# Moving the x·Wᵀ projection to the start, splitting the first row block's scaling between ScalarE and VectorE, and finishing the first two tiles one after the other

A Trainium2 kernel in raw Bass, reviewed for correctness before it was run.

## The reference

~~~python
import numpy as np
import jax
import jax.numpy as jnp
def _softmax(x, axis=-1):
    return jax.nn.softmax(x, axis=axis)
def _gelu(x):
    return jax.nn.gelu(x, approximate=True)
def _silu(x):
    return jax.nn.silu(x)
def _sigmoid(x):
    return jax.nn.sigmoid(x)
def _layernorm(x, axis=-1, eps=1e-05):
    m = jnp.mean(x, axis=axis, keepdims=True)
    v = jnp.var(x, axis=axis, keepdims=True)
    return (x - m) / jnp.sqrt(v + eps)
def _scatter_add(tgt, idx, src, axis=0):
    return tgt.at[idx].add(src)
def _segment_sum(src, seg, n):
    return jax.ops.segment_sum(src, seg, n)
kernel_name = 'mk_adj_resnorm_d1_adj_r2_083a4a'
def setup_inputs(seed: int=0):
    np.random.seed(seed)
    _w = jnp.asarray
    def _rec_inputs():
        import jax
        import jax.numpy as jnp
        _gk = jax.random.key(seed)
        x = -0.001547 + 1.001 * jax.random.normal(jax.random.fold_in(_gk, 1), (1354, 64), jnp.float32)
        _w = (1.0 + jnp.arange(1354, dtype=jnp.float32)) ** (-0.5)
        _w = _w / _w.mean()
        _pij = jnp.clip(0.0014771 * _w[:, None] * _w[None, :], 0.0, 1.0)
        _a = jax.random.uniform(jax.random.fold_in(_gk, 2), (1354, 1354)) < _pij
        _a = jnp.logical_or(_a, jnp.eye(1354, dtype=bool))
        _af = _a.astype(jnp.float32)
        _af = _af * jax.random.uniform(jax.random.fold_in(_gk, 3), (1354, 1354), jnp.float32, 0.05, 1)
        adj = _af
        return (x, adj)
    x, adj = _rec_inputs()
    def _L0_gnn_setup():
        import jax, jax.numpy as jnp
        import numpy as np
        def _laplacian(A):
            d = jnp.sum(A, axis=-1)
            dinv = 1.0 / jnp.sqrt(d)
            return A * dinv[:, None] * dinv[None, :]
        def _poly(A, theta):
            t = jax.nn.sigmoid(theta)
            N = A.shape[-1]
            P = jnp.eye(N, dtype=A.dtype)
            seg = P
            for i in range(theta.shape[0]):
                seg = seg @ A
                P = P + seg * t[i]
            return P
        key = jax.random.key(seed)
        k1, k2, k3, k4 = jax.random.split(key, 4)
        N, DIN, DOUT, K_CHEB = (2048, 64, 64, 2)
        return {'x': jax.random.normal(k1, (N, DIN), dtype=jnp.float32), 'A': jax.random.uniform(k2, (N, N), dtype=jnp.float32), 'theta': jax.random.normal(k3, (K_CHEB,), dtype=jnp.float32), 'W': jax.random.normal(k4, (DOUT, DIN), dtype=jnp.float32) / np.float32(np.sqrt(DIN)), 'b': jnp.zeros((DOUT,), dtype=jnp.float32), 'k': 4}
    _L0_gnn_all = _L0_gnn_setup()
    _L0_gnn_in = {k: v for k, v in _L0_gnn_all.items() if k in ('theta', 'W', 'b')}
    del _L0_gnn_all
    return {'x': x, 'adj': adj, 'L0_gnn_theta': _L0_gnn_in['theta'], 'L0_gnn_W': _L0_gnn_in['W'], 'L0_gnn_b': _L0_gnn_in['b']}
def reference(x, adj, L0_gnn_theta, L0_gnn_W, L0_gnn_b):
    import jax
    import jax.numpy as jnp
    def _L0_gnn_ref(x, A, theta, W, b, k):
        import jax, jax.numpy as jnp
        import numpy as np
        def _laplacian(A):
            d = jnp.sum(A, axis=-1)
            dinv = 1.0 / jnp.sqrt(d)
            return A * dinv[:, None] * dinv[None, :]
        def _poly(A, theta):
            t = jax.nn.sigmoid(theta)
            N = A.shape[-1]
            P = jnp.eye(N, dtype=A.dtype)
            seg = P
            for i in range(theta.shape[0]):
                seg = seg @ A
                P = P + seg * t[i]
            return P
        S = _laplacian(A)
        S = _poly(S, theta)
        S = _laplacian(S)
        rank = jnp.argsort(jnp.argsort(-S, axis=-1), axis=-1)
        mask = jnp.where(rank < k, jnp.float32(1.0), jnp.float32(0.0))
        S = S * mask
        x = S @ x
        return x @ W.T + b
    x = _layernorm(x + _L0_gnn_ref(x, adj, L0_gnn_theta, L0_gnn_W, L0_gnn_b, 4), axis=-1)
    return x
_drawn_inputs = setup_inputs
def setup_inputs(seed=0):
    import zlib
    import numpy as np
    out = dict(_drawn_inputs(seed))
    spreads = {'L0_gnn_b': (0.0, 0.1)}
    factors = {'L0_gnn_theta': 64.0}
    for name, (base, spread) in spreads.items():
        noise = np.random.default_rng([zlib.crc32(name.encode()), seed]).standard_normal(out[name].shape)
        drawn = base * np.exp(spread * noise) if base else spread * noise
        out[name] = jnp.asarray(drawn.astype(out[name].dtype))
    for name, factor in factors.items():
        out[name] = (out[name] * factor).astype(out[name].dtype)
    return out
~~~

## The kernel before

This version passed the check below.

~~~python
import concourse.bass as bass
import concourse.mybir as mybir
from contextlib import ExitStack
def program(nc, x, adj, adj_tail, adj_t, x_t, w_t, theta, bias, consts, out):
    f32, f32r, u32 = mybir.dt.float32, mybir.dt.float32r, mybir.dt.uint32
    ALU = mybir.AluOpType
    ACT = mybir.ActivationFunctionType
    AX = mybir.AxisListType
    N, C = x.shape
    TOP = 4
    EPS = 1e-5
    T = (N + 127) // 128
    LAST = N - 128 * (T - 1)
    KW = T - 1
    X, Y = KW, KW + 1
    K = KW + 2
    LO_FROM = {X: 64, Y: 96}
    NPAD = 128 * T
    BANK = 512
    CHUNKS = [(c, min(BANK, N - c)) for c in range(0, N, BANK)]
    SET = BANK * len(CHUNKS)
    LAST_CHUNKS = [(N - BANK, BANK), (N - 2 * BANK, BANK), (0, N - 2 * BANK)]
    RING = 4
    LOADS = K + T + T - RING
    QS = 4
    GS = 3
    DIAGS = 128 + 2 * LAST
    HEAD = 6
    def rows(t):
        return 128 if t < T - 1 else LAST
    with ExitStack() as ctx:
        def sb(name, shape, dt=f32):
            return ctx.enter_context(nc.sbuf_tensor(name, shape, dt))
        def sem(name):
            return ctx.enter_context(nc.semaphore(name))
        b_hi = sb("b_hi", [128, K, N], f32r)
        b_lo = sb("b_lo", [128, KW, N], f32r)
        at_raw = sb("at_raw", [128, 2, K, 128])
        at_hi = sb("at_hi", [128, 2, K, 128], f32r)
        at_lo = sb("at_lo", [128, 2, KW, 128], f32r)
        a_ring = sb("a_ring", [128, RING, N])
        q = sb("q", [128, QS, N])
        row_vec = sb("row_vec", [128, N])
        const_sb = sb("const_sb", [128, DIAGS + 2])
        h = sb("h", [128, T, C])
        picked = sb("picked", [128, GS, TOP, C])
        top = sb("top", [128, T, 8])
        top_at = sb("top_at", [128, T, 8], u32)
        coef = sb("coef", [128, T, TOP])
        t_gate = sb("t_gate", [128, 2])
        rowsum = sb("rowsum", [128, K])
        rinv_k = sb("rinv_k", [128, K])
        b_scale = sb("b_scale", [128, K])
        degree = sb("degree", [128, T])
        rinv = sb("rinv", [128, T])
        d = sb("d", [128, T])
        dot = sb("dot", [128, T])
        u = sb("u", [128, T])
        deg2 = sb("deg2", [128, T])
        e = sb("e", [128, T])
        work = sb("work", [128, 4, T])
        to_rows = sb("to_rows", [128, 32])
        in_rows = sb("in_rows", [128, 32])
        stats = sb("stats", [128, 6])
        mean_var = sb("mean_var", [128, T, 2])
        eps = sb("eps", [128, 1])
        std = sb("std", [128, T])
        rstd = sb("rstd", [128, T])
        part_top = sb("part_top", [128, 8 * len(LAST_CHUNKS)])
        ident = const_sb[:, 0:128]
        tail_mask = const_sb[:, DIAGS:DIAGS + 2]
        xt_sb = row_vec[0:C, :]
        wt_sb = q[0:C, 3, T * C:(T + 1) * C]
        bias_sb = q[:, 1, C:2 * C]
        th_sb = q[:, 1, 2 * C:2 * C + 2]
        t0_diags = q[:, 2, 0:DIAGS]
        t0_diag = [q[:, 2, 0:128]] * KW + [q[:, 2, 128:128 + LAST], q[:, 2, 128 + LAST:128 + 2 * LAST]]
        diag = q[:, 2, 512:768].rearrange("p (b i) -> p b i", b=2)
        y_sb = q[:, 3, 0:T * C]
        ps = ctx.enter_context(nc.psum_tensor("ps", [128, 8 * BANK], f32))
        y_ps = ps[:, 2 * SET:2 * SET + T * C]
        unread = picked[:, :, :, :].rearrange("p s j c -> p (s j c)").bitcast(mybir.dt.bfloat16)[:, 0:N]
        y_dram = nc.dram_tensor("y_dram", [N, C], f32, kind="Internal").ap()
        vec_dram = [nc.dram_tensor(f"vec{i}_dram", [NPAD], f32, kind="Internal").ap() for i in range(3)]
        a_in = [sem(f"a_in{i}") for i in range(RING)]
        pair_in = [sem(f"pair_in{k}") for k in range(K)]
        at_in = [sem(f"at_in{i}") for i in range(2)]
        th_in, bias_in, x_in, xw_in, const_in = (
            sem("th_in"), sem("bias_in"), sem("x_in"), sem("xw_in"), sem("const_in"))
        y_mm, y_copied, y_out = sem("y_mm"), sem("y_copied"), sem("y_out")
        gate_ready, cleared, t0_ready, h_init = sem("gate_ready"), sem("cleared"), sem("t0_ready"), sem("h_init")
        rs_ready, rinv_ready, scale_ready = sem("rs_ready"), sem("rinv_ready"), sem("scale_ready")
        bh_full, bl_full, diag_sum, bh_ready, b_ready = (
            sem("bh_full"), sem("bl_full"), sem("diag_sum"), sem("bh_ready"), sem("b_ready"))
        pair_hi = [sem(f"pair_hi{r}") for r in range(2)]
        pair_lo = [sem(f"pair_lo{r}") for r in range(2)]
        masked = sem("masked")
        hi_head, hi_tail = sem("hi_head"), sem("hi_tail")
        lo_head, lo_tail = sem("lo_head"), sem("lo_tail")
        steps_done = sem("steps_done")
        degree_ready = sem("degree_ready")
        sqrt_ready, newton, vec_ready, turned, vec_out, vec_in = (
            sem("sqrt_ready"), sem("newton"), sem("vec_ready"), sem("turned"), sem("vec_out"), sem("vec_in"))
        a_used, dots_done, summed = sem("a_used"), sem("dots_done"), sem("summed")
        tile_done, evacuated, chunk_done = sem("tile_done"), sem("evacuated"), sem("chunk_done")
        scaled, diag_added, maxed, ranked, coef_ready, parts = (
            sem("scaled"), sem("diag_added"), sem("maxed"), sem("ranked"), sem("coef_ready"), sem("parts"))
        gathered = [sem(f"gathered{i}") for i in range(GS)]
        last_picked = [sem(f"last_picked{j}") for j in range(TOP)]
        mixed, h_stats, h_moments = sem("mixed"), sem("h_stats"), sem("h_moments")
        std_ready, rstd_ready, normed, stored = sem("std_ready"), sem("rstd_ready"), sem("normed"), sem("stored")
        block = ctx.enter_context(nc.Block())
        def diag_cols(k):
            cols = slice(k * 128, k * 128 + 128) if k < KW else slice(KW * 128, N)
            return cols, cols.stop - cols.start
        def ring_slot(n):
            return n % RING if n < K + T else (K + T - 1 - (n - K - T)) % RING
        def lows(k):
            return k + 1 if k < KW else k
        @block.sync
        def _(sp):
            def load_a(n):
                if n >= K + T:
                    sp.wait_ge(a_used, T + 1 + n - K - T)
                elif n >= K + RING:
                    sp.wait_ge(a_used, n - K - RING + 1)
                elif n >= RING:
                    sp.wait_ge(bl_full, n - RING + 1)
                if n >= K:
                    k = n - K if n < K + T else LOADS - 1 - n
                    src = adj[k * 128:k * 128 + rows(k), :]
                elif n >= KW:
                    src = adj_tail[(n - KW) * 128:(n - KW + 1) * 128, :]
                else:
                    src = adj[n * 128:(n + 1) * 128, :]
                s = ring_slot(n)
                sp.dma_start(a_ring[0:src.shape[0], s, :], src).then_inc(a_in[s], 16)
            def load_pair(m, k):
                if m:
                    sp.wait_ge(pair_hi[0], k + 1)
                    sp.wait_ge(pair_lo[0], lows(k))
                sp.dma_start(at_raw[:, :, k, :], adj_t[m:m + 2, :, k, :].rearrange("b p i -> p b i")
                             ).then_inc(pair_in[k], 16)
            def load_at(m):
                sp.wait_ge(lo_tail, m - 3)
                sp.dma_start(at_raw[:, m % 2, :, :], adj_t[m]).then_inc(at_in[m % 2], 16)
            def spread(i):
                sp.wait_ge(turned, i + 1)
                for g in range(4):
                    sp.dma_start(vec_dram[i].rearrange("(t g c) -> g t c", g=4, c=32)[g],
                                 in_rows[32 * g:32 * g + T, :]).then_inc(vec_out, 16)
                sp.wait_ge(vec_out, 64 * (i + 1))
                if i:
                    sp.wait_ge(dots_done, i)
                else:
                    sp.wait_ge(y_mm, 1)
                sp.dma_start(row_vec[:, :], vec_dram[i][0:N].partition_broadcast(128)).then_inc(vec_in, 16)
            for k in range(K + RING):
                load_a(k)
                if k == 0:
                    sp.dma_start(th_sb, theta.partition_broadcast(128)).then_inc(th_in, 16)
                if k < K:
                    load_pair(0, k)
                if k == 0:
                    sp.dma_start(const_sb[:, :], consts).then_inc(const_in, 16)
                if k >= RING:
                    load_pair(2, k - RING)
            spread(0)
            for n in range(K + RING, K + T):
                load_a(n)
            load_at(4)
            load_at(5)
            spread(1)
            for n in range(K + T, LOADS):
                load_a(n)
            spread(2)
            for m in range(6, T):
                load_at(m)
            sp.wait_ge(normed, T - 1)
            sp.dma_start(out[0:(T - 1) * 128, :].rearrange("(t p) c -> p t c", p=128),
                         h[:, 0:T - 1, :]).then_inc(stored, 16)
            sp.wait_ge(normed, T)
            sp.dma_start(out[(T - 1) * 128:N, :], h[0:LAST, T - 1, :]).then_inc(stored, 16)
            sp.wait_ge(stored, 32)
        @block.scalar
        def _(act):
            def row_sum(k):
                act.wait_ge(a_in[k % RING], 16 * (k // RING + 1))
                nc.scalar.activation(b_hi[:, k, :], a_ring[:, k % RING, :], ACT.Copy,
                                     accum_out=rowsum[:, k:k + 1]).then_inc(rs_ready, 1)
            act.wait_ge(th_in, 16)
            nc.scalar.activation(t_gate[:, :], th_sb, ACT.Sigmoid).then_inc(gate_ready, 1)
            row_sum(0)
            for k in range(K):
                if 0 < k < K - 1:
                    row_sum(k + 1)
                act.wait_ge(scale_ready, k + 1)
                act.wait_ge(rs_ready, k + 1)
                nc.scalar.activation(b_hi[:, k, :], a_ring[:, k % RING, :], ACT.Copy,
                                     scale=b_scale[:, k:k + 1]).then_inc(bh_full, 1)
                if k == 0:
                    row_sum(1)
            def root(i):
                act.wait_ge(vec_ready, 3 * i + 1)
                nc.scalar.activation(work[:, 0, :], rinv[:, :], ACT.Sqrt).then_inc(sqrt_ready, 1)
            root(0)
            for m in range(T - 1):
                b = m % 2
                act.wait_ge(tile_done, m + 1)
                if m == 0:
                    act.wait_ge(newton, 4)
                if m == 1:
                    act.wait_ge(h_init, 1)
                if m == 3:
                    act.wait_ge(y_out, 32)
                if m >= QS:
                    act.wait_ge(ranked, m - QS + 1)
                nc.scalar.activation(q[:, m % QS, :], ps[:, b * SET:b * SET + N], ACT.Copy,
                                     scale=d[:, m:m + 1]).then_inc(evacuated, 1)
                if m == 3:
                    root(1)
                if 4 <= m + 2 < T:
                    act.wait_ge(at_in[b], 16 * (m // 2))
                    nc.scalar.activation(at_hi[:, b, 0:HEAD, :], at_raw[:, b, 0:HEAD, :], ACT.Copy).then_inc(hi_head, 1)
                    nc.scalar.activation(at_hi[:, b, HEAD:K, :], at_raw[:, b, HEAD:K, :], ACT.Copy).then_inc(hi_tail, 1)
            act.wait_ge(h_moments, T - 1)
            nc.scalar.activation(std[:, 0:T - 1], mean_var[:, 0:T - 1, 1], ACT.Sqrt, bias=eps[:, :]).then_inc(std_ready, 1)
            act.wait_ge(h_moments, T)
            nc.scalar.activation(std[0:LAST, T - 1:T], mean_var[0:LAST, T - 1, 1:2], ACT.Sqrt,
                                 bias=eps[0:LAST, :]).then_inc(std_ready, 1)
        @block.tensor
        def _(pe):
            def products(k):
                return [(at_hi, b_hi), (at_hi, b_lo), (at_lo, b_hi)] if k < KW else [(at_hi, b_hi)]
            def product(b, w, k, n, base, chunks=CHUNKS):
                left, right = products(k)[n]
                for c, cw in chunks:
                    mm = nc.tensor.matmul(ps[0:w, base + c:base + c + cw], left[:, b, k, 0:w],
                                          right[:, k, c:c + cw], start=(k == 0 and n == 0), stop=(k == K - 1))
                return mm
            def step(b, w, k, base, chunks=CHUNKS):
                for n in range(len(products(k))):
                    mm = product(b, w, k, n, base, chunks)
                return mm
            for k in range(K):
                pe.wait_ge(pair_hi[0], k + 1)
                if k < KW:
                    pe.wait_ge(bh_ready, k + 1)
                else:
                    pe.wait_ge(b_ready, k + 1)
                    pe.wait_ge(pair_lo[0], lows(k))
                for n in range(len(products(k))):
                    if n == 1:
                        pe.wait_ge(b_ready, k + 1)
                        pe.wait_ge(pair_lo[0], k + 1)
                    for m in range(2):
                        mm = product(m, 128, k, n, m * SET)
                        if k == K - 1:
                            mm.then_inc(tile_done, 1)
                if k < K - 1:
                    mm.then_inc(steps_done, 1)
            pe.wait_ge(xw_in, 32)
            for m in range(T):
                mm = nc.tensor.matmul(y_ps[0:rows(m), m * C:(m + 1) * C], xt_sb[:, m * 128:m * 128 + rows(m)],
                                      wt_sb, start=True, stop=True)
            mm.then_inc(y_mm, 1)
            with pe.Fori(0, (T - 3) // 2) as i:
                for b in range(2):
                    pe.wait_ge(evacuated, 2 * i + (b + 1))
                    for k in range(K):
                        if k == 0:
                            pe.wait_ge(lo_head, 2 * i + (b + 1))
                        if k == HEAD:
                            pe.wait_ge(lo_tail, 2 * i + (b + 1))
                        mm = step(b, 128, k, b * SET)
                    mm.then_inc(tile_done, 1)
            pe.wait_ge(evacuated, T - 2)
            pe.wait_ge(lo_tail, T - 2)
            for n, (c, cw) in enumerate(LAST_CHUNKS):
                for k in range(K):
                    mm = step(0, LAST, k, n * BANK - c, [(c, cw)])
                mm.then_inc(chunk_done, 1)
        @block.vector
        def _(dve):
            nc.vector.memset(eps[:, :], EPS)
            nc.vector.memset(dot[:, :], 1.0)
            nc.vector.memset(to_rows[:, :], 0.0).then_inc(cleared, 1)
            def inverse_of(k):
                dve.wait_ge(rs_ready, k + 1)
                nc.vector.reciprocal(rinv_k[:, k:k + 1], rowsum[:, k:k + 1]).then_inc(rinv_ready, 1)
            def scale_of(k):
                dve.wait_ge(rinv_ready, k + 1)
                nc.vector.tensor_tensor(b_scale[:, k:k + 1], rinv_k[:, k:k + 1], t_gate[:, 1:2],
                                        ALU.mult).then_inc(scale_ready, 1)
            def pair_high(r, k):
                dve.wait_ge(pair_in[k], 16 * (r + 1))
                if r:
                    if k < K - 1:
                        dve.wait_ge(steps_done, k + 1)
                    else:
                        dve.wait_ge(tile_done, 2)
                nc.vector.tensor_copy(at_hi[:, :, k, :], at_raw[:, :, k, :]).then_inc(pair_hi[r], 1)
            def diagonal(k):
                cols, w = diag_cols(k)
                dve.wait_ge(scale_ready, k + 1)
                if k >= 2:
                    dve.wait_ge(b_ready, k - 1)
                nc.vector.scalar_tensor_tensor(diag[:, k % 2, 0:w], a_ring[:, k % RING, cols], b_scale[:, k:k + 1],
                                               t0_diag[k], ALU.mult, ALU.add).then_inc(diag_sum, 1)
            def diagonal_high(k):
                cols, w = diag_cols(k)
                dve.wait_ge(diag_sum, k + 1)
                nc.vector.tensor_copy(b_hi[:, k, cols], diag[:, k % 2, 0:w]).then_inc(bh_ready, 1)
            inverse_of(0)
            dve.wait_ge(const_in, 16)
            dve.wait_ge(gate_ready, 1)
            nc.vector.tensor_scalar(t0_diags, const_sb[:, 0:DIAGS], t_gate[:, 0:1], None, ALU.mult).then_inc(t0_ready, 1)
            scale_of(0)
            pair_high(0, 0)
            dve.wait_ge(t0_ready, 1)
            diagonal(0)
            for k in range(K):
                cols, w = diag_cols(k)
                p = slice(LO_FROM.get(k, 0), 128)
                if 0 < k < K - 1:
                    inverse_of(k + 1)
                dve.wait_ge(bh_full, k + 1)
                if k < KW:
                    diagonal_high(k)
                if 0 < k < K - 1:
                    scale_of(k + 1)
                if k < KW:
                    dve.wait_ge(bh_ready, k + 1)
                lo = b_lo[:, k, :] if k < KW else b_hi[LO_FROM[k]:, k, :]
                nc.vector.scalar_tensor_tensor(lo, a_ring[p, k % RING, :], b_scale[p, k:k + 1],
                                               b_hi[p, k, :].bitcast(f32), ALU.mult, ALU.subtract).then_inc(bl_full, 1)
                if k == 0:
                    inverse_of(1)
                    scale_of(1)
                if k + 1 < K:
                    pair_high(0, k + 1)
                dve.wait_ge(bl_full, k + 1)
                if k >= KW:
                    diagonal_high(k)
                if k + 1 < K:
                    diagonal(k + 1)
                dve.wait_ge(bh_ready, k + 1)
                lo = b_lo[:, k, cols] if k < KW else b_hi[p, k, cols]
                nc.vector.tensor_tensor(lo, diag[p, k % 2, 0:w], b_hi[p, k, cols].bitcast(f32),
                                        ALU.subtract).then_inc(b_ready, 1)
                if k >= RING:
                    pair_high(1, k - RING)
            nc.vector.tensor_copy(degree[:, :], rowsum[:, 0:T]).then_inc(degree_ready, 1)
            dve.wait_ge(degree_ready, 1)
            nc.vector.tensor_copy(degree[64:LAST, T - 1:T], rowsum[64:LAST, Y:Y + 1]).then_inc(degree_ready, 1)
            dve.wait_ge(degree_ready, 2)
            def inverse_root(i, degrees, result):
                nc.vector.reciprocal(rinv[:, :], degrees).then_inc(vec_ready, 1)
                dve.wait_ge(sqrt_ready, i + 1)
                nc.vector.tensor_tensor(work[:, 1, :], work[:, 0, :], work[:, 0, :], ALU.mult).then_inc(newton, 1)
                dve.wait_ge(newton, 4 * i + 1)
                nc.vector.tensor_tensor(work[:, 2, :], work[:, 1, :], degrees, ALU.mult).then_inc(newton, 1)
                dve.wait_ge(newton, 4 * i + 2)
                nc.vector.tensor_scalar(work[:, 3, :], work[:, 2, :], -0.5, 1.5, ALU.mult, ALU.add).then_inc(newton, 1)
                dve.wait_ge(newton, 4 * i + 3)
                nc.vector.tensor_tensor(result, work[:, 3, :], work[:, 0, :], ALU.mult).then_inc(newton, 1)
                dve.wait_ge(newton, 4 * i + 4)
            def turn(i, vector_copied):
                vector_copied.then_inc(vec_ready, 1)
                dve.wait_ge(vec_ready, [2, 3, 5][i])
                if i:
                    dve.wait_ge(vec_out, 64 * i)
                nc.vector.transpose(in_rows[:, :], to_rows[:, :]).then_inc(turned, 1)
            def dots(i):
                dve.wait_ge(vec_in, 16 * (i + 1))
                for k in range(T):
                    if i == 0:
                        n, t = K + k, k
                    else:
                        n, t = (K + T - 1 - k if k < RING else K + T + k - RING), T - 1 - k
                    p = rows(t)
                    s = ring_slot(n)
                    dve.wait_ge(a_in[s], 16 * sum(ring_slot(j) == s for j in range(n + 1)))
                    if k or i:
                        dve.wait_ge(a_used, T * i + k)
                    nc.vector.scalar_tensor_tensor(unread[0:p, :], a_ring[0:p, s, :], 1.0,
                                                   row_vec[0:p, :], ALU.mult, ALU.mult,
                                                   accum_out=dot[0:p, t:t + 1]).then_inc(a_used, 1)
                dve.wait_ge(a_used, T * (i + 1))
            dve.wait_ge(cleared, 1)
            inverse_root(0, degree[:, :], d[:, :])
            turn(0, nc.vector.tensor_copy(to_rows[:, 0:T], d[:, :]))
            dve.wait_ge(x_in, 32)
            dve.wait_ge(bias_in, 16)
            nc.vector.tensor_tensor(h[:, 0:T - 1, :], h[:, 0:T - 1, :],
                                    bias_sb.unsqueeze(1).broadcast_to([128, T - 1, C]), ALU.add)
            nc.vector.tensor_tensor(h[0:LAST, T - 1, :], h[0:LAST, T - 1, :], bias_sb[0:LAST, :],
                                    ALU.add).then_inc(h_init, 1)
            for k in range(K - RING, K):
                pair_high(1, k)
            dve.wait_ge(y_mm, 1)
            nc.vector.tensor_copy(y_sb[:, 0:(T - 1) * C], y_ps[:, 0:(T - 1) * C])
            nc.vector.tensor_copy(y_sb[0:LAST, (T - 1) * C:], y_ps[0:LAST, (T - 1) * C:]).then_inc(y_copied, 1)
            dots(0)
            nc.vector.tensor_tensor(u[:, :], dot[:, :], rinv[:, :], ALU.mult).then_inc(dots_done, 1)
            dve.wait_ge(dots_done, 1)
            nc.vector.tensor_scalar(work[:, 1, :], u[:, :], t_gate[:, 1:2], None, ALU.mult).then_inc(summed, 1)
            dve.wait_ge(summed, 1)
            turn(1, nc.vector.scalar_tensor_tensor(to_rows[:, 0:T], d[:, :], t_gate[:, 0:1], work[:, 1, :],
                                                   ALU.mult, ALU.add))
            dots(1)
            nc.vector.tensor_tensor(deg2[:, :], dot[:, :], d[:, :], ALU.mult).then_inc(dots_done, 1)
            dve.wait_ge(dots_done, 2)
            nc.vector.tensor_scalar(deg2[:, :], deg2[:, :], 1.0, None, ALU.add).then_inc(summed, 1)
            dve.wait_ge(summed, 2)
            inverse_root(1, deg2[:, :], e[:, :])
            turn(2, nc.vector.tensor_tensor(to_rows[:, 0:T], d[:, :], e[:, :], ALU.mult))
            dve.wait_ge(vec_in, 48)
            def add_diagonal(m, after):
                p = rows(m)
                mm = slice(m * 128, m * 128 + p)
                dve.wait_ge(scaled, after)
                nc.vector.scalar_tensor_tensor(q[0:p, m % QS, mm], ident[0:p, 0:p], e[0:p, m:m + 1],
                                               q[0:p, m % QS, mm], ALU.mult, ALU.add).then_inc(diag_added, 1)
                dve.wait_ge(diag_added, m + 1)
            def locate(m):
                p = rows(m)
                dve.wait_ge(maxed, m + 1)
                nc.vector.max_index(top_at[0:p, m, :], top[0:p, m, :], q[0:p, m % QS, :]).then_inc(ranked, 1)
                nc.vector.tensor_scalar(coef[0:p, m, :], top[0:p, m, 0:TOP], e[0:p, m:m + 1], None,
                                        ALU.mult).then_inc(coef_ready, 1)
            def rank(m):
                s = q[:, m % QS, :]
                dve.wait_ge(evacuated, m + 1)
                nc.vector.tensor_tensor(s, s, row_vec[:, :], ALU.mult).then_inc(scaled, 1)
                add_diagonal(m, m + 1)
                nc.vector.max(top[:, m, :], s).then_inc(maxed, 1)
                locate(m)
            def rank_part(n):
                m, p = T - 1, LAST
                c, cw = LAST_CHUNKS[n]
                s = q[0:p, m % QS, c:c + cw]
                dve.wait_ge(chunk_done, n + 1)
                nc.vector.scalar_tensor_tensor(s, ps[0:p, n * BANK:n * BANK + cw], d[0:p, m:m + 1],
                                               row_vec[0:p, c:c + cw], ALU.mult, ALU.mult).then_inc(scaled, 1)
                if n == 0:
                    add_diagonal(m, m + 1)
                else:
                    dve.wait_ge(scaled, m + 1 + n)
                nc.vector.max(part_top[0:p, 8 * n:8 * n + 8], s).then_inc(parts, 1)
            def rank_last():
                m, p = T - 1, LAST
                dve.wait_ge(parts, len(LAST_CHUNKS))
                nc.vector.max(top[0:p, m, :], part_top[0:p, :]).then_inc(maxed, 1)
                locate(m)
            def mix(m):
                p = rows(m)
                if m < T - 1:
                    dve.wait_ge(gathered[m % GS], 16 * TOP * (m // GS + 1))
                dve.wait_ge(coef_ready, m + 1)
                for j in range(TOP):
                    if m == T - 1:
                        dve.wait_ge(last_picked[j], 16)
                    if j:
                        dve.wait_ge(mixed, TOP * m + j)
                    nc.vector.scalar_tensor_tensor(h[0:p, m, :], picked[0:p, m % GS, j, :], coef[0:p, m, j:j + 1],
                                                   h[0:p, m, :], ALU.mult, ALU.add).then_inc(mixed, 1)
                dve.wait_ge(mixed, TOP * (m + 1))
                if m:
                    dve.wait_ge(h_moments, m)
                nc.vector.bn_stats(stats[0:p, :], h[0:p, m, :]).then_inc(h_stats, 1)
                dve.wait_ge(h_stats, m + 1)
                nc.vector.bn_aggr(mean_var[0:p, m, :], stats[0:p, :]).then_inc(h_moments, 1)
            def normalise(i, lo, hi):
                p = rows(hi - 1)
                dve.wait_ge(std_ready, i + 1)
                nc.vector.reciprocal(rstd[0:p, lo:hi], std[0:p, lo:hi]).then_inc(rstd_ready, 1)
                dve.wait_ge(rstd_ready, i + 1)
                for m in range(lo, hi):
                    nc.vector.tensor_scalar(h[0:p, m, :], h[0:p, m, :], mean_var[0:p, m, 0:1], rstd[0:p, m:m + 1],
                                            ALU.subtract, ALU.mult).then_inc(normed, 1)
            for i in range((T - 1) // 2):
                rank(2 * i)
                rank(2 * i + 1)
                if i:
                    mix(2 * i - 2)
                    mix(2 * i - 1)
            rank_part(0)
            mix(T - 3)
            mix(T - 2)
            rank_part(1)
            normalise(0, 0, T - 1)
            rank_part(2)
            rank_last()
            mix(T - 1)
            normalise(1, T - 1, T)
        @block.gpsimd
        def _(pool):
            def masked_y(y_raw, y_half, ready, count):
                pool.tensor_scalar(y_raw, y_raw, tail_mask[:, 1:2], None, ALU.mult).then_inc(masked, 1)
                pool.tensor_scalar(y_half, y_half.bitcast(f32), tail_mask[:, 0:1], None, ALU.mult).then_inc(masked, 1)
                pool.wait_ge(masked, 2 * count)
                pool.tensor_tensor(y_half, y_half.bitcast(f32), y_raw, ALU.add).then_inc(*ready)
            def pair_low(r, k):
                if k == X:
                    return
                pool.wait_ge(pair_hi[r], k + 1)
                ready = (lo_head, 2) if r and k == HEAD - 1 else (lo_tail, 2) if r and k == Y else (pair_lo[r], 1)
                if k < KW:
                    pool.tensor_tensor(at_lo[:, :, k, :], at_raw[:, :, k, :], at_hi[:, :, k, :].bitcast(f32),
                                       ALU.subtract).then_inc(*ready)
                else:
                    masked_y(at_raw[:, :, Y, :], at_hi[:, :, Y, :], ready, r + 1)
            def low_half(m):
                b = m % 2
                pool.wait_ge(hi_head, m - 3)
                pool.tensor_tensor(at_lo[:, b, 0:HEAD, :], at_raw[:, b, 0:HEAD, :],
                                   at_hi[:, b, 0:HEAD, :].bitcast(f32), ALU.subtract).then_inc(lo_head, 1)
                pool.wait_ge(hi_tail, m - 3)
                pool.tensor_tensor(at_lo[:, b, HEAD:KW, :], at_raw[:, b, HEAD:KW, :],
                                   at_hi[:, b, HEAD:KW, :].bitcast(f32), ALU.subtract)
                masked_y(at_raw[:, b, Y, :], at_hi[:, b, Y, :], (lo_tail, 1), m - 1)
            def gather(m):
                p = rows(m)
                pool.wait_ge(ranked, m + 1)
                if m >= GS:
                    pool.wait_ge(mixed, TOP * (m - GS + 1))
                for j in range(TOP):
                    pool.indirect_dma_start(picked[0:p, m % GS, j, :], None, y_dram,
                                            bass.IndirectOffsetOnAxis(top_at[0:p, m, j:j + 1], 0)
                                            ).then_inc(gathered[m % GS] if m < T - 1 else last_picked[j], 16)
            pool.wait_ge(const_in, 16)
            for k in range(K):
                pair_low(0, k)
                if k == K - 3:
                    pool.dma_start(xt_sb, x_t).then_inc(xw_in, 16)
                    pool.dma_start(wt_sb, w_t).then_inc(xw_in, 16)
                    pool.dma_start(bias_sb, bias.partition_broadcast(128)).then_inc(bias_in, 16)
                    pool.dma_start(h[:, 0:T - 1, :], x[0:(T - 1) * 128, :].rearrange("(t p) c -> p t c", p=128)
                                   ).then_inc(x_in, 16)
                    pool.dma_start(h[0:LAST, T - 1, :], x[(T - 1) * 128:N, :]).then_inc(x_in, 16)
                if k >= RING:
                    pair_low(1, k - RING)
            for k in range(K - RING, K):
                pair_low(1, k)
            pool.wait_ge(y_copied, 1)
            pool.dma_start(y_dram[0:(T - 1) * 128, :].rearrange("(t p) c -> p t c", p=128),
                           y_sb[:, 0:(T - 1) * C].rearrange("p (t c) -> p t c", c=C)).then_inc(y_out, 16)
            pool.dma_start(y_dram[(T - 1) * 128:N, :], y_sb[0:LAST, (T - 1) * C:]).then_inc(y_out, 16)
            low_half(4)
            low_half(5)
            pool.wait_ge(y_out, 32)
            for i in range((T - 1) // 2):
                low_half(i + 6)
                gather(2 * i)
                gather(2 * i + 1)
            gather(T - 1)
def _tail_rows(n):
    import numpy as _np
    whole = n // 128 * 128
    rest = _np.arange(whole + 64, n)
    first = _np.arange(whole, whole + 64)
    mask = _np.zeros((128, 2), _np.float32)
    mask[0:64] = -1, 1
    y = _np.full(128, whole)
    y[0:64] = first
    at = 64
    for at, kind in ((64, (1, 0)), (64 + len(rest), (-1, 1)), (96, (1, 0))):
        y[at:at + len(rest)] = rest
        mask[at:at + len(rest)] = kind
    return _np.concatenate([first, first, y]), mask
_SHAPE = (1354, 64)
def kernel(**inputs):
    import numpy as _np
    import concourse.bacc as _bacc
    from concourse import mybir as _mybir
    from concourse.bass_utils import run_bass_kernel_spmd as _run
    nc = _bacc.Bacc("TRN2", target_bir_lowering=False, num_devices=1)
    adj = _np.asarray(inputs["adj"])
    n = adj.shape[0]
    whole, tiles = n // 128, (n + 127) // 128
    tail, mask = _tail_rows(n)
    adj_t = _np.zeros((tiles, 128, whole + 2, 128), adj.dtype)
    steps = _np.concatenate([_np.arange(whole * 128), tail]).reshape(whole + 2, 128)
    for m in range(tiles):
        part = adj[m * 128:(m + 1) * 128]
        adj_t[m, :, :, 0:part.shape[0]] = part.T[steps].transpose(1, 0, 2)
    ones = _np.zeros((128, 128 + 2 * (n - whole * 128)), _np.float32)
    ones[:, 0:128] = _np.eye(128)
    for s in range(2):
        for p in range(128):
            ones[p, 128 + s * (n - whole * 128) + tail[s * 128 + p] - whole * 128] = 1
    laid_out = {
        "x": inputs["x"], "adj": adj, "adj_tail": adj[tail], "adj_t": adj_t, "x_t": inputs["x"].T, "w_t": inputs["L0_gnn_W"].T,
        "theta": inputs["L0_gnn_theta"], "bias": inputs["L0_gnn_b"],
        "consts": _np.concatenate([ones, mask], axis=1),
    }
    arrays, args = {}, []
    for name, a in laid_out.items():
        a = _np.ascontiguousarray(a)
        arrays[f"in_{name}"] = a
        args.append(nc.dram_tensor(f"in_{name}", a.shape, _mybir.dt.from_np(a.dtype), kind="ExternalInput").ap())
    args.append(nc.dram_tensor("out_0", _SHAPE, _mybir.dt.float32, kind="ExternalOutput").ap())
    program(nc, *args)
    r = _run(nc, [arrays], core_ids=[0])
    return r.results[0]["out_0"]
~~~

## The change

The change shortens the start of the kernel and the path to the first finished tile. The transposed features and weights arrive in one early load and are multiplied before the adjacency products, so y is copied out and stored during the setup loop. For the first row block, ScalarE sums and scales columns 0 to 639 while VectorE handles the rest. The first two output tiles share steps 0 to 8, and then tile 0 runs its last three steps before tile 1, so that its evacuation overlaps tile 1's products.

~~~diff
--- before.py
+++ after.py
@@ -1,8 +1,8 @@
 import concourse.bass as bass
 import concourse.mybir as mybir
 from contextlib import ExitStack
-def program(nc, x, adj, adj_tail, adj_t, x_t, w_t, theta, bias, consts, out):
+def program(nc, x, adj, adj_tail, adj_t, xw_t, theta, bias, consts, out):
     f32, f32r, u32 = mybir.dt.float32, mybir.dt.float32r, mybir.dt.uint32
     ALU = mybir.AluOpType
     ACT = mybir.ActivationFunctionType
     AX = mybir.AxisListType
@@ -24,8 +24,10 @@
     LOADS = K + T + T - RING
     QS = 4
     GS = 3
     DIAGS = 128 + 2 * LAST
+    TOGETHER = KW - 1
+    SPLIT = 640
     HEAD = 6
     def rows(t):
         return 128 if t < T - 1 else LAST
     with ExitStack() as ctx:
@@ -48,8 +50,9 @@
         top_at = sb("top_at", [128, T, 8], u32)
         coef = sb("coef", [128, T, TOP])
         t_gate = sb("t_gate", [128, 2])
         rowsum = sb("rowsum", [128, K])
+        split_sums = sb("split_sums", [128, 2])
         rinv_k = sb("rinv_k", [128, K])
         b_scale = sb("b_scale", [128, K])
         degree = sb("degree", [128, T])
         rinv = sb("rinv", [128, T])
@@ -68,10 +71,11 @@
         rstd = sb("rstd", [128, T])
         part_top = sb("part_top", [128, 8 * len(LAST_CHUNKS)])
         ident = const_sb[:, 0:128]
         tail_mask = const_sb[:, DIAGS:DIAGS + 2]
-        xt_sb = row_vec[0:C, :]
-        wt_sb = q[0:C, 3, T * C:(T + 1) * C]
+        xw_sb = q[0:C, 0:2, :].rearrange("p s n -> p (s n)")[:, 0:N + C]
+        xt_sb = q[0:C, 0, :]
+        wt_sb = q[0:C, 1, 0:C]
         bias_sb = q[:, 1, C:2 * C]
         th_sb = q[:, 1, 2 * C:2 * C + 2]
         t0_diags = q[:, 2, 0:DIAGS]
         t0_diag = [q[:, 2, 0:128]] * KW + [q[:, 2, 128:128 + LAST], q[:, 2, 128 + LAST:128 + 2 * LAST]]
@@ -88,8 +92,9 @@
         th_in, bias_in, x_in, xw_in, const_in = (
             sem("th_in"), sem("bias_in"), sem("x_in"), sem("xw_in"), sem("const_in"))
         y_mm, y_copied, y_out = sem("y_mm"), sem("y_copied"), sem("y_out")
         gate_ready, cleared, t0_ready, h_init = sem("gate_ready"), sem("cleared"), sem("t0_ready"), sem("h_init")
+        split_ready = sem("split_ready")
         rs_ready, rinv_ready, scale_ready = sem("rs_ready"), sem("rinv_ready"), sem("scale_ready")
         bh_full, bl_full, diag_sum, bh_ready, b_ready = (
             sem("bh_full"), sem("bl_full"), sem("diag_sum"), sem("bh_ready"), sem("b_ready"))
         pair_hi = [sem(f"pair_hi{r}") for r in range(2)]
@@ -151,11 +156,10 @@
                                  in_rows[32 * g:32 * g + T, :]).then_inc(vec_out, 16)
                 sp.wait_ge(vec_out, 64 * (i + 1))
                 if i:
                     sp.wait_ge(dots_done, i)
-                else:
-                    sp.wait_ge(y_mm, 1)
                 sp.dma_start(row_vec[:, :], vec_dram[i][0:N].partition_broadcast(128)).then_inc(vec_in, 16)
+            sp.dma_start(xw_sb, xw_t).then_inc(xw_in, 16)
             for k in range(K + RING):
                 load_a(k)
                 if k == 0:
                     sp.dma_start(th_sb, theta.partition_broadcast(128)).then_inc(th_in, 16)
@@ -185,19 +189,22 @@
         @block.scalar
         def _(act):
             def row_sum(k):
                 act.wait_ge(a_in[k % RING], 16 * (k // RING + 1))
-                nc.scalar.activation(b_hi[:, k, :], a_ring[:, k % RING, :], ACT.Copy,
-                                     accum_out=rowsum[:, k:k + 1]).then_inc(rs_ready, 1)
+                w = N if k else SPLIT
+                into = rowsum[:, k:k + 1] if k else split_sums[:, 0:1]
+                nc.scalar.activation(b_hi[:, k, 0:w], a_ring[:, k % RING, 0:w], ACT.Copy,
+                                     accum_out=into).then_inc(rs_ready, 1)
             act.wait_ge(th_in, 16)
             nc.scalar.activation(t_gate[:, :], th_sb, ACT.Sigmoid).then_inc(gate_ready, 1)
             row_sum(0)
             for k in range(K):
                 if 0 < k < K - 1:
                     row_sum(k + 1)
                 act.wait_ge(scale_ready, k + 1)
                 act.wait_ge(rs_ready, k + 1)
-                nc.scalar.activation(b_hi[:, k, :], a_ring[:, k % RING, :], ACT.Copy,
+                w = N if k else SPLIT
+                nc.scalar.activation(b_hi[:, k, 0:w], a_ring[:, k % RING, 0:w], ACT.Copy,
                                      scale=b_scale[:, k:k + 1]).then_inc(bh_full, 1)
                 if k == 0:
                     row_sum(1)
             def root(i):
@@ -229,8 +236,13 @@
             nc.scalar.activation(std[0:LAST, T - 1:T], mean_var[0:LAST, T - 1, 1:2], ACT.Sqrt,
                                  bias=eps[0:LAST, :]).then_inc(std_ready, 1)
         @block.tensor
         def _(pe):
+            pe.wait_ge(xw_in, 16)
+            for m in range(T):
+                mm = nc.tensor.matmul(y_ps[0:rows(m), m * C:(m + 1) * C], xt_sb[:, m * 128:m * 128 + rows(m)],
+                                      wt_sb, start=True, stop=True)
+            mm.then_inc(y_mm, 1)
             def products(k):
                 return [(at_hi, b_hi), (at_hi, b_lo), (at_lo, b_hi)] if k < KW else [(at_hi, b_hi)]
             def product(b, w, k, n, base, chunks=CHUNKS):
                 left, right = products(k)[n]
@@ -241,30 +253,29 @@
             def step(b, w, k, base, chunks=CHUNKS):
                 for n in range(len(products(k))):
                     mm = product(b, w, k, n, base, chunks)
                 return mm
-            for k in range(K):
+            for k in range(TOGETHER):
                 pe.wait_ge(pair_hi[0], k + 1)
-                if k < KW:
-                    pe.wait_ge(bh_ready, k + 1)
-                else:
-                    pe.wait_ge(b_ready, k + 1)
-                    pe.wait_ge(pair_lo[0], lows(k))
-                for n in range(len(products(k))):
+                pe.wait_ge(bh_ready, k + 1)
+                for n in range(3):
                     if n == 1:
                         pe.wait_ge(b_ready, k + 1)
                         pe.wait_ge(pair_lo[0], k + 1)
                     for m in range(2):
                         mm = product(m, 128, k, n, m * SET)
-                        if k == K - 1:
-                            mm.then_inc(tile_done, 1)
-                if k < K - 1:
-                    mm.then_inc(steps_done, 1)
-            pe.wait_ge(xw_in, 32)
-            for m in range(T):
-                mm = nc.tensor.matmul(y_ps[0:rows(m), m * C:(m + 1) * C], xt_sb[:, m * 128:m * 128 + rows(m)],
-                                      wt_sb, start=True, stop=True)
-            mm.then_inc(y_mm, 1)
+                mm.then_inc(steps_done, 1)
+            for m in range(2):
+                for k in range(TOGETHER, K):
+                    if m == 0:
+                        pe.wait_ge(b_ready, k + 1)
+                        pe.wait_ge(pair_hi[0], k + 1)
+                        pe.wait_ge(pair_lo[0], lows(k))
+                    mm = step(m, 128, k, m * SET)
+                    if k == K - 1:
+                        mm.then_inc(tile_done, 1)
+                    elif m == 1:
+                        mm.then_inc(steps_done, 1)
             with pe.Fori(0, (T - 3) // 2) as i:
                 for b in range(2):
                     pe.wait_ge(evacuated, 2 * i + (b + 1))
                     for k in range(K):
@@ -285,8 +296,16 @@
             nc.vector.memset(eps[:, :], EPS)
             nc.vector.memset(dot[:, :], 1.0)
             nc.vector.memset(to_rows[:, :], 0.0).then_inc(cleared, 1)
             def inverse_of(k):
+                if k == 0:
+                    dve.wait_ge(a_in[0], 16)
+                    nc.vector.reduce_sum(split_sums[:, 1:2], a_ring[:, 0, SPLIT:], AX.X).then_inc(split_ready, 1)
+                    dve.wait_ge(split_ready, 1)
+                    dve.wait_ge(rs_ready, 1)
+                    nc.vector.tensor_tensor(rowsum[:, 0:1], split_sums[:, 0:1], split_sums[:, 1:2],
+                                            ALU.add).then_inc(split_ready, 1)
+                    dve.wait_ge(split_ready, 2)
                 dve.wait_ge(rs_ready, k + 1)
                 nc.vector.reciprocal(rinv_k[:, k:k + 1], rowsum[:, k:k + 1]).then_inc(rinv_ready, 1)
             def scale_of(k):
                 dve.wait_ge(rinv_ready, k + 1)
@@ -311,13 +330,15 @@
                 cols, w = diag_cols(k)
                 dve.wait_ge(diag_sum, k + 1)
                 nc.vector.tensor_copy(b_hi[:, k, cols], diag[:, k % 2, 0:w]).then_inc(bh_ready, 1)
             inverse_of(0)
+            scale_of(0)
+            dve.wait_ge(scale_ready, 1)
+            nc.vector.tensor_scalar(b_hi[:, 0, SPLIT:], a_ring[:, 0, SPLIT:], b_scale[:, 0:1], None,
+                                    ALU.mult).then_inc(split_ready, 1)
+            pair_high(0, 0)
             dve.wait_ge(const_in, 16)
-            dve.wait_ge(gate_ready, 1)
             nc.vector.tensor_scalar(t0_diags, const_sb[:, 0:DIAGS], t_gate[:, 0:1], None, ALU.mult).then_inc(t0_ready, 1)
-            scale_of(0)
-            pair_high(0, 0)
             dve.wait_ge(t0_ready, 1)
             diagonal(0)
             for k in range(K):
                 cols, w = diag_cols(k)
@@ -330,8 +351,10 @@
                 if 0 < k < K - 1:
                     scale_of(k + 1)
                 if k < KW:
                     dve.wait_ge(bh_ready, k + 1)
+                if k == 0:
+                    dve.wait_ge(split_ready, 3)
                 lo = b_lo[:, k, :] if k < KW else b_hi[LO_FROM[k]:, k, :]
                 nc.vector.scalar_tensor_tensor(lo, a_ring[p, k % RING, :], b_scale[p, k:k + 1],
                                                b_hi[p, k, :].bitcast(f32), ALU.mult, ALU.subtract).then_inc(bl_full, 1)
                 if k == 0:
@@ -347,8 +370,12 @@
                 dve.wait_ge(bh_ready, k + 1)
                 lo = b_lo[:, k, cols] if k < KW else b_hi[p, k, cols]
                 nc.vector.tensor_tensor(lo, diag[p, k % 2, 0:w], b_hi[p, k, cols].bitcast(f32),
                                         ALU.subtract).then_inc(b_ready, 1)
+                if k == 1:
+                    dve.wait_ge(y_mm, 1)
+                    nc.vector.tensor_copy(y_sb[:, 0:(T - 1) * C], y_ps[:, 0:(T - 1) * C])
+                    nc.vector.tensor_copy(y_sb[0:LAST, (T - 1) * C:], y_ps[0:LAST, (T - 1) * C:]).then_inc(y_copied, 1)
                 if k >= RING:
                     pair_high(1, k - RING)
             nc.vector.tensor_copy(degree[:, :], rowsum[:, 0:T]).then_inc(degree_ready, 1)
             dve.wait_ge(degree_ready, 1)
@@ -397,11 +424,8 @@
             nc.vector.tensor_tensor(h[0:LAST, T - 1, :], h[0:LAST, T - 1, :], bias_sb[0:LAST, :],
                                     ALU.add).then_inc(h_init, 1)
             for k in range(K - RING, K):
                 pair_high(1, k)
-            dve.wait_ge(y_mm, 1)
-            nc.vector.tensor_copy(y_sb[:, 0:(T - 1) * C], y_ps[:, 0:(T - 1) * C])
-            nc.vector.tensor_copy(y_sb[0:LAST, (T - 1) * C:], y_ps[0:LAST, (T - 1) * C:]).then_inc(y_copied, 1)
             dots(0)
             nc.vector.tensor_tensor(u[:, :], dot[:, :], rinv[:, :], ALU.mult).then_inc(dots_done, 1)
             dve.wait_ge(dots_done, 1)
             nc.vector.tensor_scalar(work[:, 1, :], u[:, :], t_gate[:, 1:2], None, ALU.mult).then_inc(summed, 1)
@@ -532,22 +556,21 @@
             pool.wait_ge(const_in, 16)
             for k in range(K):
                 pair_low(0, k)
                 if k == K - 3:
-                    pool.dma_start(xt_sb, x_t).then_inc(xw_in, 16)
-                    pool.dma_start(wt_sb, w_t).then_inc(xw_in, 16)
                     pool.dma_start(bias_sb, bias.partition_broadcast(128)).then_inc(bias_in, 16)
                     pool.dma_start(h[:, 0:T - 1, :], x[0:(T - 1) * 128, :].rearrange("(t p) c -> p t c", p=128)
                                    ).then_inc(x_in, 16)
                     pool.dma_start(h[0:LAST, T - 1, :], x[(T - 1) * 128:N, :]).then_inc(x_in, 16)
+                if k == K - 1:
+                    pool.wait_ge(y_copied, 1)
+                    pool.dma_start(y_dram[0:(T - 1) * 128, :].rearrange("(t p) c -> p t c", p=128),
+                                   y_sb[:, 0:(T - 1) * C].rearrange("p (t c) -> p t c", c=C)).then_inc(y_out, 16)
+                    pool.dma_start(y_dram[(T - 1) * 128:N, :], y_sb[0:LAST, (T - 1) * C:]).then_inc(y_out, 16)
                 if k >= RING:
                     pair_low(1, k - RING)
             for k in range(K - RING, K):
                 pair_low(1, k)
-            pool.wait_ge(y_copied, 1)
-            pool.dma_start(y_dram[0:(T - 1) * 128, :].rearrange("(t p) c -> p t c", p=128),
-                           y_sb[:, 0:(T - 1) * C].rearrange("p (t c) -> p t c", c=C)).then_inc(y_out, 16)
-            pool.dma_start(y_dram[(T - 1) * 128:N, :], y_sb[0:LAST, (T - 1) * C:]).then_inc(y_out, 16)
             low_half(4)
             low_half(5)
             pool.wait_ge(y_out, 32)
             for i in range((T - 1) // 2):
@@ -590,9 +613,9 @@
     for s in range(2):
         for p in range(128):
             ones[p, 128 + s * (n - whole * 128) + tail[s * 128 + p] - whole * 128] = 1
     laid_out = {
-        "x": inputs["x"], "adj": adj, "adj_tail": adj[tail], "adj_t": adj_t, "x_t": inputs["x"].T, "w_t": inputs["L0_gnn_W"].T,
+        "x": inputs["x"], "adj": adj, "adj_tail": adj[tail], "adj_t": adj_t, "xw_t": _np.concatenate([_np.asarray(inputs["x"]).T, _np.asarray(inputs["L0_gnn_W"]).T], axis=1),
         "theta": inputs["L0_gnn_theta"], "bias": inputs["L0_gnn_b"],
         "consts": _np.concatenate([ones, mask], axis=1),
     }
     arrays, args = {}, []
~~~

## The check

The check is the build for the chip, then a run in the instruction-level simulator with its race detector on. The run must end, and the outputs must be finite and agree with the reference within bounds. The ways it can end:

A. it passes
B. a data race: two accesses to the same memory (SBUF, PSUM or DRAM) that nothing orders, a PSUM bank conflict among them
C. a semaphore race: a wait that different increments can meet, or an increment or clear that is not ordered with a wait and can change what the wait sees
D. deadlock or hang: instructions wait on each other for ever, whether the build finds the cycle, the simulator stops, or the run times out
E. NaN or inf turns up in an output or on the way
F. wrong values: finite, but they differ from the reference by more than the check allows
G. a read of memory that was never written or still holds another tile's data, or an access out of bounds
H. the build refuses the kernel: no space, an operand or instruction that the hardware rules do not allow, or a check of the builder such as low-precision accumulation
I. the chip stops the program with an error

## The review, before the run

Constants: N=1354, T=11, LAST=74, KW=10, K=12, TOGETHER=9, SPLIT=640.

**Gate without its own wait (least trusted).** `dve.wait_ge(gate_ready, 1)` is gone, yet `scale_of(0)` and `t0_diags` read `t_gate`. ScalarE issues the Sigmoid before `row_sum(0)`, and `inverse_of(0)` waits `rs_ready` 1 first. An increment on a later compute instruction of an in-order engine covers the earlier compute write. The passing version already relied on this: its first `y_sb` copy carries no increment and is covered by the second's `y_copied`. `gate_ready` is now incremented but never awaited, which is harmless.

**Split of block 0.**
- Both ScalarE passes at k=0 use `w = SPLIT`, so they touch only `b_hi[:, 0, 0:640]`. VectorE writes 640 to 1353. The bytes are disjoint.
- `split_sums` columns 0 and 1 have separate writers. The add waits for `split_ready` 1 and `rs_ready` 1, the reciprocal waits for `split_ready` 2, and the scaling waits for `scale_ready` 1.
- The diagonal overwrite of columns 0 to 127 lies inside ScalarE's part and follows `bh_full` 1.
- The low half waits for `bh_full`, `bh_ready` and `split_ready` 3.
- TensorE waits for `bh_ready` 1 before its first product of block 0. That increment comes from a VectorE instruction after the 640-column-onward write, and after VectorE's wait on ScalarE.
- `a_ring` slot 0 is reloaded only after `bl_full` 1, which follows every reader. VectorE's new wait `a_in[0]` ≥ 16 therefore cannot see the second load.
- `split_ready` has three increments, all from VectorE, with waits 1, 2 and 3.

**Aliases in `q`.**
- The flattened load covers slot 0 and columns 0 to 63 of slot 1, partitions 0 to 63. Bias holds columns 64 to 127 and theta 128 to 129, so nothing overlaps.
- Slots 0 and 1 are overwritten by evacuations after `tile_done` 1 and 2, which come after the y matmuls in TensorE's order. Slot 1 also waits for `h_init`.
- `row_vec` no longer holds xᵀ, so dropping the `y_mm` wait in `spread(0)` is sound.
- `y_sb` is alone in slot 3 until evacuation 3, which waits `y_out` 32.

**Projection.** One DMA increments `xw_in` to 16, and the wait is 16. The DRAM array is [64, 1418], matching N+C. Output columns 3072 to 3775 are banks 6 and 7. The 64-column blocks do not cross a bank, and the tile products use banks 0 to 5, so VectorE's early copy meets no TensorE write in its bank.

**Tile order and counts.**
- Steps 0 to 8 give `steps_done` 1 to 9. Tile 1 at k=9 and 10 gives 10 and 11, after tile 0 has used the same operands.
- `pair_high(1, k)` waits for k+1 up to 11, then `tile_done` 2.
- `lows(9)`, `lows(10)`, `lows(11)` are 10, 10, 11, and `pair_lo[0]` reaches 11 because X is skipped.
- `b_ready` k+1 implies `bh_ready` k+1.
- Start is set only at k=0, n=0, so the split order still accumulates. Evacuation 0 reads banks 0 to 2 while tile 1 writes banks 3 to 5.

**Deadlock.** VectorE's `y_mm` wait at k=1 depends only on the first DMA. GpSimd's `y_copied` wait comes after `pair_low(0, 11)`, so TensorE's last steps are fed. `pair_high(1, 9)` now needs tile 0 to finish and all `b_ready` values, and those come from the VectorE loop that has already ended. The x and bias loads do not wait on it.

**Build and space.** By hand, SBUF use is about 211,800 bytes per partition before padding, against about 208 KiB left of the 224 KiB after the descriptor scratch, as the Trainium skill's SBUF page gives it. `split_sums` adds 8 bytes. `reduce_sum` writes fp32. The new `tensor_scalar` writes f32r as the existing `tensor_copy` into `b_hi` does. The argument order matches `laid_out`.

**Numerics.** Only the summation order of 128 row sums changes, which is a last-bit effect. A top-4 flip is very unlikely. Any difference in rounding the high half is taken up by the low half.

Chances: A 87%, B 4%, C 2%, D 2%, E 0.5%, F 2%, G 0.5%, H 1.5%, I 0.5%.

Forecast: A

## The result

The version passed the check.

## Which parts matter

Each of these was run through the same check:

- the change without its part at lines 189 to 252 (from `nc.scalar.activation(b_hi[:, k, :], a_ring[:, k % RING, :], ACT.Copy,`) of the kernel before: read memory that it had not written, or went out of bounds ("RuntimeError: Attempt to read data for sbuf tensor split_sums (id: 22) accessed memory that's uninitialized")
- the change without its part at lines 258 to 319 (from `if k == K - 1:`) of the kernel before: read memory that it had not written, or went out of bounds ("RuntimeError: Attempt to read data for sbuf tensor rowsum (id: 21) accessed memory that's uninitialized")

## Why

**Row sum of block 0.** ScalarE writes `split_sums[:, 0:1]` and VectorE writes `split_sums[:, 1:2]`. The add runs after `dve.wait_ge(split_ready, 1)` and `dve.wait_ge(rs_ready, 1)`, and the reciprocal after `dve.wait_ge(split_ready, 2)`. Two runs with a part left out show that these two sides are one change:
- Without the part starting in `row_sum`, the run stopped at an unwritten read of `split_sums`. The old `row_sum(0)` fills `rowsum`, so the add finds column 0 of `split_sums` unwritten.
- Without the part at lines 258 to 319, the run stopped at `rowsum`. For block 0 ScalarE's sum then goes only to `split_sums`, and no add fills column 0 of `rowsum` before the reciprocal reads it.

**The two writers of `b_hi[:, 0, :]`.** After `scale_ready` reaches 1, both engines may write. ScalarE is limited by `w = N if k else SPLIT` to columns 0 to 639. VectorE writes `b_hi[:, 0, SPLIT:]`. Keeping width N in ScalarE's scaling pass would leave two unordered writes to columns 640 to 1353 (not run).

TensorE's first product of block 0 waits for `pair_hi[0]` 1 and `bh_ready` 1. `diagonal_high(0)` gives the latter after `dve.wait_ge(bh_full, k + 1)` and behind VectorE's own write in program order. The low half also waits for `split_ready` 3.

**The dropped gate wait.** `scale_of(0)` reads `t_gate` with no wait on `gate_ready`. The Sigmoid precedes `row_sum(0)` on ScalarE, and `inverse_of(0)` waits for the `rs_ready` of that later instruction. The race detector accepted the version.

**Early projection.** One load gives `xw_in` 16, and TensorE waits for 16. The load ends at column 63 of slot 1 in `q`; bias starts at column 64 and theta at 128. The results lie in banks 6 and 7 and the tile products in banks 0 to 5, so VectorE's copy meets no TensorE write there.

The projection has to move ahead of TensorE's step k=2. VectorE's `dve.wait_ge(y_mm, 1)` now stands at the end of trip k=1. TensorE's step k=2 needs `bh_ready` 3, which VectorE gives on trip k=2, after that wait. With the projection still behind all steps, TensorE would wait at k=2 for VectorE, and VectorE at k=1 for TensorE (not run).

**`row_vec`.** It no longer holds the transposed features, so the first broadcast has no earlier reader and `spread(0)` may drop its `y_mm` wait.

**Tile order.** Steps 0 to 8 give `steps_done` 1 to 9. Tile 1 gives 10 and 11 under `elif m == 1:`, after tile 0 has run the same steps. `pair_high(1, k)` rewrites both tiles' part of `at_hi`. An increment from tile 0 would let it overwrite what tile 1 still reads (not run). In the tile products `start` is set only at k=0, n=0, and each of the two tiles has its own banks, so accumulation survives the new order.

**What is not settled.** Both shortened runs end at an early read, so they say nothing about the tile order, the aliases in `q` or the early copy of y. Those rest on reading and on the pass of the whole version. No timing is shown.

## On a chip

The pass leaves open whether the Sigmoid's `t_gate` has landed on a chip when the later `rs_ready` increment lets VectorE read it. The Trainium skill's PSUM page says ScalarE's queue is strict FIFO and that an engine-attached update fires when its instruction completes, but it does not state that an earlier instruction's write is visible by then. No chip run is shown.

## The review in hindsight

The forecast was right. The deciding step was to replace each removed or moved wait by another chain, or to show that no conflicting access is left. The `gate_ready` wait became "ScalarE issues the Sigmoid before `row_sum(0)`, and `inverse_of(0)` waits `rs_ready` 1 first". The `y_mm` wait in `spread(0)` fell away because `row_vec` no longer holds xᵀ.

The counts for `split_ready` (three increments, waits 1, 2 and 3) and `steps_done` (9 shared, then 10 and 11 from tile 1) agree with the code. The review also followed the new sums from writer to reader, and the two shortened runs stop at exactly those buffers.

One thing it could have said: `diagonal_high(0)` comes before the wait for `split_ready` 3. TensorE's first read of columns 640 and up therefore rests on the same in-order argument as the gate. The review gave that order, but named the argument least trusted only for `t_gate`.

## What to carry to other kernels

When one reduction is divided between two engines, follow the partial results, their sum and the old destination to every reader; with either side missing here, the run stopped at an unwritten buffer. For each wait that a change removes, name the increment that still orders the two accesses, or show that no conflicting access is left; the pass here does not show that an increment on a later instruction is enough on a chip. For each wait that moves earlier, check that its producer does not stand behind anything that needs what the waiter gives after that wait.
